# A change to a kernel

A Trainium2 kernel in raw Bass. Each change is traced through the code before it is run; then its result is given, and at the end why.

## The inputs

From the reference program:

~~~python
kernel_name = 'mk_adj_preln_d2_adj_r2_819f32'
~~~

The reference program's inputs, by name, type and shape:

~~~text
x: float32 [3327, 256]
adj: float32 [3327, 3327]
L0_gnn_W1: float32 [256, 64]
L0_gnn_W2: float32 [64, 64]
L0_gnn_W3: float32 [256, 64]
L0_gnn_U1: float32 [2, 256, 256]
L0_gnn_U2: float32 [2, 256, 256]
L0_gnn_U3: float32 [2, 256, 256]
L0_gnn_gamma: float32 [256]
L0_gnn_beta: float32 [256]
L1_gnn_weight: float32 [256, 256]
L1_gnn_bias: float32 [256]
L1_gnn_node_w: float32 [256, 1]
L1_gnn_edge_w: float32 [256, 256]
~~~

## The kernel

This version passes the check below. Parts that the changes do not touch are left out, as marked.

~~~python
from contextlib import ExitStack
import numpy as np
import concourse.bass as bass
from concourse import mybir
ALU = mybir.AluOpType
ACT = mybir.ActivationFunctionType
F32 = mybir.dt.float32
F16 = mybir.dt.float16
BF16 = mybir.dt.bfloat16
I8 = mybir.dt.int8
AX = mybir.AxisListType
P = 128
N = 3327
NT = -(-N // P)
NPAD = NT * P
D = 256
DA = 64
KC = D // P
HALF = NT // 2
CH = 512
NCH = -(-N // CH)
NPAIR = NT // 2
GRP = 4
NGRP = -(-NT // GRP)
EPS = 1e-5
P_NUC = 0.9
NEG_BIG = -9000000000000000.0
BISECT = 19
LOG_STEP = 8.0
LEAST = 0.9 * (1 - P_NUC) / N
HROW = D + 1 + NT
TRIPLES = -(-NT // 3)
BEATS = 2 * BISECT + 2
LAST = TRIPLES - 1
FIRST_PART = 10
APART = 14
HALVES = 8 * NT // LAST
MARGIN = 2.0 ** -19
PIECES = (0, 7, 14, 20, 26)
NPIECE = len(PIECES) - 1
class Own:
    def __init__(self, eng, sem):
        self.eng, self.sem, self.base, self.n = eng, sem, 0, 0
    def start(self, base):
        self.base, self.n = base, 0
    def link(self, ins):
        self.n += 1
        ins.then_inc(self.sem, 1)
        self.eng.wait_ge(self.sem, self.base + self.n)
def chunk_width(c):
    return min(CH, N - c * CH)
def group_blocks(q):
    return range(GRP * q, min(GRP * q + GRP, NT))
def program(nc, x, adjT, adjR, W1T, W2, W3, U1, U2, U3, gamma, beta, weight, bias, node_w, edge_w, ident_in, out):
    with ExitStack() as ctx:
        def scratch(name, shape):
            return nc.dram_tensor(name, shape, F32, kind="Internal").ap()
# ... lines 58 to 63 left out
        psum = [ctx.enter_context(nc.psum_tensor(f"bank{b}", [P, CH], F32)) for b in range(8)]
        def sb_in(stack):
            return lambda name, shape, dt: stack.enter_context(nc.sbuf_tensor(name, shape, dt))
        def sem_in(stack):
            held = []
            def sem(name):
                held.append(stack.enter_context(nc.semaphore(name)))
                return held[-1]
            def cleared():
                with nc.Block() as block:
                    @block.gpsimd
                    def _(pool):
                        for s in held:
                            pool.sem_clear(s)
            return sem, cleared
        sb = sb_in(ctx)
        ident = sb("ident", [P, P], F32)
        rinv = sb("rinv", [P, NT], F32)
        cinv = sb("cinv", [P, NT], F32)
        csum = sb("csum", [P, NT], F32)
        with ExitStack() as l0:
            sb0 = sb_in(l0)
            later = [sb0(n, [P, NPAD], F16) for n in ("qs1", "kh1", "kl1")]
            with ExitStack() as s0:
                sbs = sb_in(s0)
                qs, kh2, kl2 = (sbs(n, [P, NPAD], F16) for n in ("qs0", "kh0", "kl0"))
                wq2 = sbs("wq2", [P, KC, P], F32)
                wk2 = sbs("wk2", [P, KC, P], F32)
                hb = sbs("hb", [P, NT, HROW], F32)
                phase_h(nc, sem_in, psum, sb_in, locals())
                layer_step(nc, sem_in, psum, sb_in, 0, (qs, kh2, kl2), hb, hb, locals())
            with ExitStack() as s1:
                sbs = sb_in(s1)
                x2 = sbs("x2", [P, NT, 2 * D], F32)
                xab = sbs("xab", [P, NT, D], F32)
                layer_step(nc, sem_in, psum, sb_in, 1, later, x2, xab, locals())
        with ExitStack() as l1:
            sb1 = sb_in(l1)
            hth = sb1("hth", [P, KC, NPAD], F16)
            htl = sb1("htl", [P, KC, NPAD], F16)
            sup = sb1("sup", [P, NT, 2 * D], F16)
            natt_in = sb1("natt_in", [P, NT], F32)
            adj = sb1("e_adj", [P, 3, NPAD], F32)
            adj_in = [l1.enter_context(nc.semaphore(f"e_adj_in{i}")) for i in range(3)]
            phase_mid(nc, sem_in, psum, sb_in, locals())
            phase_edges(nc, sem_in, psum, sb_in, locals())
def phase_h(nc, sem_in, psum, sb_in, env):
    x, W1T, W2, W3, ident_in = env["x"], env["W1T"], env["W2"], env["W3"], env["ident_in"]
    ident, hb = env["ident"], env["hb"]
    qs, kh2, kl2, wq2, wk2 = (env[n] for n in ("qs", "kh2", "kl2", "wq2", "wk2"))
    BATCH = (0, 2, 6, 10, 14, 18, 22, 26)
    NB = len(BATCH) - 1
    psW, psX, psK = psum[0], psum[1:4], psum[4:8]
    with ExitStack() as c:
# ... lines 118 to 128 left out
        S = {n: sem("h_" + n) for n in (
# ... lines 130 to 135 left out
            def load(i):
                tiles = slice(BATCH[i], BATCH[i + 1])
                sp.dma_start(xs[:, tiles, :], x[:, tiles, :]).then_inc(x_in[i], 16)
# ... lines 139 to 149 left out
        def _(pool):
# ... lines 151 to 164 left out
            def keep(t):
                pool.wait_ge(S["q_high"], t + 1)
                nc.gpsimd.tensor_copy(qs[0:DA, t * P:(t + 1) * P], q16[0:DA, t % 4, :]).then_inc(S["q_kept"], 1)
            own.link(nc.gpsimd.memset(power[:], -0.5))
            for i in range(NB + 2):
# ... lines 170 to 175 left out
        def _(dve):
            own = Own(dve, S["own_dve"])
            def statistics(i):
                dve.wait_ge(x_in[i], 16)
                for t in range(BATCH[i], BATCH[i + 1]):
                    own.link(nc.vector.bn_stats(stat[:, t], xs[:, t]))
                for t in range(BATCH[i], BATCH[i + 1]):
                    nc.vector.bn_aggr(mv[:, t], stat[:, t]).then_inc(S["moments"], 1)
            def low_parts(t):
                cols = slice(t * P, (t + 1) * P)
                dve.wait_ge(S["k_high"], t + 1)
                dve.wait_ge(S["q_high"], t + 1)
                nc.vector.tensor_tensor(kl2[:, cols], psK[t % 4][:, 0:P], kh2[:, cols], ALU.subtract)
                nc.vector.tensor_tensor(qs[DA:P, cols], psK[t % 4][DA:P, P:2 * P], q16[DA:P, t % 4, :], ALU.subtract).then_inc(S["qk_low"], 1)
            statistics(0)
            statistics(1)
# ... lines 192 to 199 left out
        def _(act):
            def positive(t):
                batch = next(i for i in range(NB) if BATCH[i + 1] > t)
                act.wait_ge(S["roots_ready"], batch + 1)
                nc.scalar.activation(hb[:, t, 0:D], xs[:, t], ACT.Relu, scale=inv[:, t:t + 1], bias=nmr[:, t:t + 1]).then_inc(S["h_ready"], 1)
            def columns(t):
                act.wait_ge(S["xt_done"], t + 1)
                if t >= 2:
                    act.wait_ge(S["qk_done"], t - 1)
                nc.scalar.activation(xT[:, t % 2], psX[t % 3][:, 0:D].rearrange("p (c n) -> p c n", c=KC), ACT.Copy).then_inc(S["xt_ready"], 1)
            def high_parts(t):
                act.wait_ge(S["qk_done"], t + 1)
                nc.scalar.activation(kh2[:, t * P:(t + 1) * P], psK[t % 4][:, 0:P], ACT.Copy).then_inc(S["k_high"], 1)
                if t >= 4:
                    act.wait_ge(S["qk_low"], t - 3)
                    act.wait_ge(S["q_kept"], t - 3)
                nc.scalar.activation(q16[:, t % 4, :], psK[t % 4][:, P:2 * P], ACT.Copy).then_inc(S["q_high"], 1)
            act.wait_ge(S["w12_done"], 1)
            for half in range(2):
# ... lines 219 to 228 left out
        def _(pe):
            def turn(t):
                pe.wait_ge(S["h_ready"], t + 1)
                if t >= 3:
                    pe.wait_ge(S["xt_ready"], t - 2)
                for k in range(KC):
                    last = nc.tensor.transpose(psX[t % 3][:, k * P:(k + 1) * P], hb[:, t, k * P:(k + 1) * P], ident[:])
                last.then_inc(S["xt_done"], 1)
            def project(t):
                pe.wait_ge(S["xt_ready"], t + 1)
                if t >= 4:
                    pe.wait_ge(S["qk_low"], t - 3)
                for n, w in enumerate((wk2, wq2)):
                    for k in range(KC):
                        last = nc.tensor.matmul(psK[t % 4][:, n * P:(n + 1) * P], w[:, k, :], xT[:, t % 2, k, :], start=(k == 0), stop=(k == KC - 1))
                last.then_inc(S["qk_done"], 1)
            pe.wait_ge(S["w12_in"], 32)
            for k in range(KC):
# ... lines 247 to 257 left out
def due(b, start, stop, count):
    def before(x):
        return min(max(x - start, 0), stop - start) * count // (stop - start)
    return range(before(b), before(b + 1))
def roles(g):
    return [r for r in (0, 1, 2) if 3 * g + r < NT]
def load_order(g):
    return [r for r in ((1, 0) if g == LAST else (2, 0, 1)) if r in roles(g)]
def home(g, r):
    return 3 * (g % 2) + (2 - r if g == LAST else (r + g // 2) % 3)
def rate(it):
    if it + 1 < BISECT:
        up = 2.0 ** (LOG_STEP / 2 ** (it + 1))
        return up, 1.0 / up
    return 1.0 - MARGIN, 2.0 ** (-LOG_STEP / 2 ** it) * (1.0 - MARGIN)
def layer_step(nc, sem_in, psum, sb_in, s, qk, s_op, a_op, env):
# ... lines 274 to 277 left out
    SW = D * (s + 1)
    SN = SW + (1 - s)
    SX = NT if s == 0 else 0
    tag = f"s{s}_"
    NSLAB = 2 if s else 3
    RSX, RXA = (1, 2) if s else (6, 3)
    TURN, STRIDE = 21, 5
    psL, psT, psA, psS = psum[0:2], psum[2:4], psum[4:6], psum[6:8]
    LOADS = [(g, r) for g in range(TRIPLES) for r in load_order(g)]
    DONE = [(g, r) for g in range(TRIPLES) for r in roles(g)]
    USES = []
    ITEMS = ("turn", "su", "zu", "qk") if s == 0 else ()
# ... lines 290 to 295 left out
    PLACE = {use: v for v, use in enumerate(USES)}
    def sweeps(g, b):
        return [HALVES * g + h for h in due(b, 12 if s == 1 and g == 0 else 3, BEATS - 1, HALVES)] if g < LAST else []
    SWEPT = {}
    for g in range(LAST):
        for b in range(BEATS):
            for h in sweeps(g, b):
                if h % (2 * NPIECE) == 2 * NPIECE - 1:
                    beat = (g, b + 3) if b + 3 < 2 * BISECT else (g + 1, b + 3 - 2 * BISECT)
                    SWEPT.setdefault(beat, []).append(h // (2 * NPIECE))
    with ExitStack() as c:
# ... lines 307 to 312 left out
        wT = sb(tag + "wT", [P, 2, CH], F32)
        sx_out = sb(tag + "sx_out", [P, RSX, SW], F32)
        xa_out = sb(tag + "xa_out", [P, RXA, D], F32)
        mx = sb(tag + "mx", [P, 6, NCH], F32)
        nb, Z, target, mid, hit, mass, kept, rk = (
            sb(tag + n, [P, 6], F32) for n in ("nb", "Z", "target", "mid", "hit", "mass", "kept", "rk"))
        cnt, gap, base, over, sgn, fac, mean = (sb(tag + n, [P, 1], F32) for n in ("cnt", "gap", "base", "over", "sgn", "fac", "mean"))
        u12 = sb(tag + "u12", [P, KC, 2 * D], F32)
        S = {n: sem(tag + n) for n in (
            "lg_done", "lg_free", "nb_ready", "exp_done", "w_ready", "rk_ready", "tr_done", "ev_done", "ax_done",
            "acc_free", "slab_used", "sa_free", "rows_zero", "a_eval", "a_begun", "a_base", "a_over", "a_sgn", "a_fac", "a_mid",
            "weights")}
        if s == 0:
            strip = sb("strip", [P, 2, 7 * P], F32)
            strip_in = [sem(f"strip_in{i}") for i in range(2)]
            parts = sb("parts", [P, NT, 1 + NT], F32)
            u3 = sb("s0_u3", [P, KC, 2 * D], F32)
            xT = sb("s0_xT", [P, 2 * KC, P], F32)
            su_out = sb("s0_su_out", [P, 2 * D], F32)
            zu_out = sb("s0_zu_out", [P, 2 * D], F32)
            q16 = sb("s0_q16", [P, P], F16)
            wq2, wk2 = env["wq2"], env["wk2"]
            qs1, kh1, kl1 = env["later"]
            S.update({n: sem(tag + n) for n in (
                "col_done", "csum_done", "rsum_ready", "rinv_ready", "turned", "xt_ready", "xt_stored", "su_done", "su_taken", "su_stored",
                "zu_done", "zu_taken", "zu_stored", "qk_done", "k_high", "q_high", "qk_low", "q_kept")})
        else:
            xT = sb("s1_xT", [P, 2, D], F32)
            xt_in = [sem(f"s1_xt_in{i}") for i in range(2)]
            x2_in = [sem(f"s1_x2_in{i}") for i in range(NPIECE)]
            S.update({n: sem(tag + n) for n in ("xab_in", "sx_stored", "c_own", "cinv_ready", "x2_ready")})
            xa_stored = [sem(f"{tag}xa_stored{i}") for i in range(2)]
        slab_in = [sem(f"{tag}slab_in{i}") for i in range(NSLAB)]
        mass_done = [sem(f"{tag}mass{r}") for r in range(2)]
        begun, mid_ready, hit_ready = ([sem(f"{tag}{n}{r}") for r in range(2)] for n in ("begun", "mid", "hit"))
        def st(t, g, r):
            k = 3 * (g % 2) + r
            return t[:, k:k + 1]
        def row(g, r):
            return rows[:, home(g, r), 0:N]
        def w2d(ap):
            return ap.rearrange("(c p) n -> p c n", p=P)
        def bank_of(kind, i):
            return psT[PLACE[kind, i] % 2]
        c.callback(cleared)
        block = c.enter_context(nc.Block())
        @block.sync
        def _(sp):
            def strips(i):
                t, p = divmod(i, NPIECE)
                n = PIECES[p + 1] - PIECES[p]
                if i >= NSLAB:
                    sp.wait_ge(S["slab_used"], i - NSLAB + 1)
                sp.dma_start(slab[:, i % NSLAB, 0:n, :], adjT[t, :, PIECES[p]:PIECES[p + 1], :]).then_inc(slab_in[i % NSLAB], 16)
                if s == 0:
                    if i >= 2:
                        sp.wait_ge(S["slab_used"], i - 1)
                    sp.dma_start(strip[:, i % 2, 0:n * P], adjR[t, :, PIECES[p] * P:PIECES[p + 1] * P]).then_inc(strip_in[i % 2], 16)
                elif p == 0:
                    if t >= 2:
                        sp.wait_ge(S["slab_used"], NPIECE * (t - 1))
                    sp.dma_start(xT[:, t % 2], sxT_d[t]).then_inc(xt_in[t % 2], 16)
            if s == 1:
                for p in range(NPIECE):
                    tiles = slice(PIECES[p], PIECES[p + 1])
                    sp.dma_start(s_op[:, tiles, :], su_d[tiles].rearrange("t p d -> p t d")).then_inc(x2_in[p], 16)
            for i in range(NSLAB):
                strips(i)
            sp.dma_start(u12[:, :, 0:D], w2d(U1[1 - s])).then_inc(S["weights"], 16)
            sp.dma_start(u12[:, :, D:2 * D], w2d(U2[1 - s])).then_inc(S["weights"], 16)
            if s == 0:
                for k in range(2):
                    sp.dma_start(u3[:, :, k * D:(k + 1) * D], w2d(U3[k])).then_inc(S["weights"], 16)
            else:
                sp.dma_start(a_op[:], zu_d[:, :, D:2 * D].rearrange("t p d -> p t d")).then_inc(S["xab_in"], 16)
            for i in range(NSLAB, NPIECE * NT):
                strips(i)
        @block.gpsimd
        def _(pool):
            if s == 0:
                for t in range(NT):
                    pool.wait_ge(S["q_high"], t + 1)
                    nc.gpsimd.tensor_copy(qs1[0:DA, t * P:(t + 1) * P], q16[0:DA, :]).then_inc(S["q_kept"], 1)
        @block.scalar
        def _(act):
            def exponent(l):
                g, r = LOADS[l]
                act.wait_ge(S["nb_ready"], l + 1)
                nc.scalar.activation(row(g, r), row(g, r), ACT.Exp, bias=st(nb, g, r),
                                     accum_out=st(Z, g, r)).then_inc(S["exp_done"], 1)
            def begin(g, r):
                act.wait_ge(S["exp_done"], LOADS.index((g, r)) + 1)
                nc.scalar.activation(st(target, g, 2), st(Z, g, r), ACT.Copy, scale=2.0 * P_NUC).then_inc(S["a_begun"], 1)
                nc.scalar.activation(st(mid, g, 2), st(Z, g, r), ACT.Copy, scale=-LEAST * 2.0 ** LOG_STEP).then_inc(S["a_begun"], 1)
                act.wait_ge(S["a_begun"], 2 * (g + 1))
            def sides(g, it):
                up, down = rate(it)
                last = -1.0 if it + 1 == BISECT else 1.0
                nc.scalar.activation(base[:], st(mid, g, 2), ACT.Identity, scale=float(N), bias=st(target, g, 2)).then_inc(S["a_base"], 1)
                nc.scalar.activation(fac[:], st(mid, g, 2), ACT.Copy, scale=last * (down - up) / 2).then_inc(S["a_fac"], 1)
                nc.scalar.activation(mean[:], st(mid, g, 2), ACT.Copy, scale=last * (down + up) / 2).then_inc(S["a_fac"], 1)
            def above(g, n):
                act.wait_ge(S["a_base"], n + 1)
                act.wait_ge(S["a_eval"], 2 * n + 1)
                nc.scalar.activation(over[:], cnt[:], ACT.Identity, scale=st(mid, g, 2), bias=base[:]).then_inc(S["a_over"], 1)
            def settle(g, n):
                act.wait_ge(S["a_over"], n + 1)
                act.wait_ge(S["a_eval"], 2 * n + 2)
                nc.scalar.activation(sgn[:], gap[:], ACT.Sign, scale=-2.0, bias=over[:]).then_inc(S["a_sgn"], 1)
                act.wait_ge(S["a_sgn"], n + 1)
                act.wait_ge(S["a_fac"], 2 * n + 2)
                nc.scalar.activation(st(mid, g, 2), sgn[:], ACT.Identity, scale=fac[:], bias=mean[:]).then_inc(S["a_mid"], 1)
                act.wait_ge(S["a_mid"], n + 1)
            def evacuate(n):
                w = P * len(group_blocks(n % NGRP))
                act.wait_ge(S["tr_done"], n + 1)
                if n >= 2:
                    act.wait_ge(S["ax_done"], n - 1)
                nc.scalar.activation(wT[:, n % 2, 0:w], bank_of("quad", n)[:, 0:w], ACT.Copy).then_inc(S["ev_done"], 1)
            def attended(f):
                act.wait_ge(S["ax_done"], NGRP * (f + 1))
                act.wait_ge(S["rk_ready"], f + 1)
                if s == 0 and f >= RXA:
                    act.wait_ge(S["turned"], f - RXA + 1)
                if s == 1 and f >= RXA:
                    act.wait_ge(xa_stored[f % 2], 16 * (f // 2))
                nc.scalar.activation(xa_out[:, f % RXA], psA[f % 2][:, 0:D], ACT.Copy, scale=rk[:, f % 6:f % 6 + 1]).then_inc(S["acc_free"], 1)
                if s == 1:
                    act.wait_ge(S["acc_free"], f + 1)
                    act.dma_start(xa_d[f], xa_out[:, f % 2]).then_inc(xa_stored[f % 2], 16)
            def swept(t):
                act.wait_ge(S["slab_used"], NPIECE * (t + 1))
                if s == 0 and t >= RSX:
                    act.wait_ge(S["turned"], t - RSX + 1)
                if s == 1 and t >= 1:
                    act.wait_ge(S["sx_stored"], 16 * t)
                if s == 0:
                    nc.scalar.activation(parts[:, t, :], psS[t % 2][:, D:SN + NT], ACT.Copy).then_inc(S["col_done"], 1)
                nc.scalar.activation(sx_out[:, t % RSX], psS[t % 2][:, 0:SW], ACT.Copy).then_inc(S["sa_free"], 1)
                if s == 1:
                    act.wait_ge(S["sa_free"], t + 1)
                    act.dma_start(sx_d[t], sx_out[:, 0]).then_inc(S["sx_stored"], 16)
            def columns(t):
                act.wait_ge(S["turned"], t + 1)
                if t >= 1:
                    act.wait_ge(S["qk_done"], t)
                    act.wait_ge(S["xt_stored"], 16 * t)
                nc.scalar.activation(xT[:], bank_of("turn", t).rearrange("p (c n) -> p c n", n=P), ACT.Copy).then_inc(S["xt_ready"], 1)
            def send_columns(t):
                act.wait_ge(S["xt_ready"], t + 1)
                act.dma_start(sxT_d[t], flat(xT[:, 0:KC, :])).then_inc(S["xt_stored"], 16)
            def mixed(t):
                act.wait_ge(S["su_done"], t + 1)
                act.wait_ge(S["rinv_ready"], t // 3 + 1)
                if t >= 1:
                    act.wait_ge(S["su_stored"], 16 * t)
                nc.scalar.activation(su_out[:, 0:D], bank_of("su", t)[:, 0:D], ACT.Copy, scale=rinv[:, t:t + 1]).then_inc(S["su_taken"], 1)
                nc.scalar.activation(su_out[:, D:2 * D], bank_of("su", t)[:, D:2 * D], ACT.Copy).then_inc(S["su_taken"], 1)
            def send_mixed(t):
                act.wait_ge(S["su_taken"], 2 * (t + 1))
                act.dma_start(su_d[t], su_out[:]).then_inc(S["su_stored"], 16)
            def mixed_attended(t):
                act.wait_ge(S["zu_done"], t + 1)
                if t >= 1:
                    act.wait_ge(S["zu_stored"], 16 * t)
                nc.scalar.activation(zu_out[:], bank_of("zu", t)[:], ACT.Copy).then_inc(S["zu_taken"], 1)
            def send_attended(t):
                act.wait_ge(S["zu_taken"], t + 1)
                act.dma_start(zu_d[t], zu_out[:]).then_inc(S["zu_stored"], 16)
            def high_parts(t):
                act.wait_ge(S["qk_done"], t + 1)
                nc.scalar.activation(kh1[:, t * P:(t + 1) * P], bank_of("qk", t)[:, 0:P], ACT.Copy).then_inc(S["k_high"], 1)
                if t >= 1:
                    act.wait_ge(S["qk_low"], t)
                    act.wait_ge(S["q_kept"], t)
                nc.scalar.activation(q16[:], bank_of("qk", t)[:, P:2 * P], ACT.Copy).then_inc(S["q_high"], 1)
            def item(t, after):
                if after == 1:
# ... lines 491 to 501 left out
            def beats(g, h):
                if g == LAST:
                    return (2 * h, 2 * h + 1) if h <= NGRP + 3 else (h + NGRP + 4,)
                return (h,)
# ... lines 506 to 522 left out
            def fill_end(r, b):
                t = 3 * LAST + r
                for q in due(b, 1, 1 + NGRP, NGRP):
                    evacuate(NGRP * t + q)
                if b == 9:
                    attended(t)
                if s == 0:
                    item(t, b - 9)
            act.wait_ge(S["rows_zero"], 1)
            for l in range(3):
                exponent(l)
            for g in range(TRIPLES):
                r, rounds = (1, FIRST_PART) if g == LAST else (2, BISECT)
                begin(g, r)
                for it in range(rounds):
                    n = BISECT * g + it
                    nc.scalar.activation(adump[:], row(g, r), ACT.Sign, bias=st(mid, g, 2), accum_out=cnt[:]).then_inc(S["a_eval"], 1)
                    sides(g, it)
                    for b in beats(g, 2 * it):
                        fill(g, b)
                    above(g, n)
                    act.wait_ge(S["a_eval"], 2 * n + 1)
                    nc.scalar.activation(adump[:], row(g, r), ACT.Relu, bias=st(mid, g, 2), accum_out=gap[:]).then_inc(S["a_eval"], 1)
                    for b in beats(g, 2 * it + 1):
                        fill(g, b)
                    settle(g, n)
            for b in range(2 * FIRST_PART + NGRP + 4, 2 * BISECT):
                fill(LAST, b)
            for r in roles(LAST):
                for b in range(APART + 1):
                    fill_end(r, b)
            if s == 0:
                for n in ("xt_stored", "su_stored", "zu_stored"):
                    act.wait_ge(S[n], 16 * NT)
            else:
                act.wait_ge(S["sx_stored"], 16 * NT)
                for i in range(2):
                    act.wait_ge(xa_stored[i], 16 * (NT // 2))
        @block.vector
        def _(dve):
            def take(n):
                l, ch = divmod(n, NCH)
                g, r = LOADS[l]
                w = chunk_width(ch)
                if ch == 0 and g >= 2:
                    old = next(q for q in roles(g - 2) if home(g - 2, q) == home(g, r))
                    dve.wait_ge(S["tr_done"], NGRP * (3 * (g - 2) + old + 1))
                dve.wait_ge(S["lg_done"], n + 1)
                nc.vector.tensor_scalar(rows[:, home(g, r), ch * CH:ch * CH + w], psL[n % 2][:, 0:w], 1.0, None, ALU.mult, ALU.max,
                                        accum_out=mx[:, home(g, r), ch:ch + 1]).then_inc(S["lg_free"], 1)
            def highest(l):
                g, r = LOADS[l]
                dve.wait_ge(S["lg_free"], NCH * (l + 1))
                nc.vector.tensor_reduce(st(nb, g, r), mx[:, home(g, r)], AX.X, ALU.max, negate=True).then_inc(S["nb_ready"], 1)
            def begin(g, r):
                dve.wait_ge(S["exp_done"], LOADS.index((g, r)) + 1)
                nc.vector.tensor_scalar(st(target, g, r), st(Z, g, r), P_NUC, None, ALU.mult).then_inc(begun[r], 1)
                nc.vector.tensor_scalar(st(mid, g, r), st(Z, g, r), LEAST * 2.0 ** LOG_STEP, None, ALU.mult).then_inc(begun[r], 1)
            def evaluate(g, it, r):
                n = BISECT * g + it
                if it == 0:
                    dve.wait_ge(begun[r], 2 * (g + 1))
                else:
                    dve.wait_ge(mid_ready[r], n)
                if n + r >= 1:
                    dve.wait_ge(mass_done[1 - r], n + r)
                nc.vector.scalar_tensor_tensor(out=dump[:], in0=row(g, r), scalar=st(mid, g, r), in1=row(g, r),
                                               op0=ALU.is_gt, op1=ALU.mult, accum_out=st(mass, g, r)).then_inc(mass_done[r], 1)
            def judge(g, it, r):
                n = BISECT * g + it
                up, down = rate(it)
                dve.wait_ge(mass_done[r], n + 1)
                nc.vector.tensor_scalar(st(hit, g, r), st(mass, g, r), st(target, g, r), up - down, ALU.is_ge, ALU.mult).then_inc(hit_ready[r], 1)
            def move(g, it, r):
                n = BISECT * g + it
                dve.wait_ge(hit_ready[r], n + 1)
                nc.vector.tensor_scalar(st(mid, g, r), st(hit, g, r), rate(it)[1], st(mid, g, r), ALU.add, ALU.mult).then_inc(mid_ready[r], 1)
            def alone(it):
                n = BISECT * LAST + it
                if it == 0:
                    dve.wait_ge(begun[0], 2 * (LAST + 1))
                    dve.wait_ge(mass_done[1], n)
                else:
                    dve.wait_ge(mid_ready[0], n)
                nc.vector.scalar_tensor_tensor(out=dump[:], in0=row(LAST, 0), scalar=st(mid, LAST, 0), in1=row(LAST, 0),
                                               op0=ALU.is_gt, op1=ALU.mult, accum_out=st(mass, LAST, 0)).then_inc(mass_done[0], 1)
                judge(LAST, it, 0)
                move(LAST, it, 0)
            def take_over():
                dve.wait_ge(S["a_mid"], BISECT * LAST + FIRST_PART)
                nc.vector.tensor_scalar(st(target, LAST, 1), st(Z, LAST, 1), P_NUC, None, ALU.mult).then_inc(begun[1], 1)
                nc.vector.tensor_scalar(st(mid, LAST, 1), st(mid, LAST, 2), -1.0, None, ALU.mult).then_inc(mid_ready[1], 1)
# ... lines 615 to 628 left out
            def cut(g, r):
                f = 3 * g + r
                if r == 2:
                    dve.wait_ge(S["a_mid"], BISECT * (g + 1))
                elif (g, r) == (LAST, 1):
                    dve.wait_ge(mid_ready[1], BISECT * TRIPLES - FIRST_PART + 1)
                else:
                    dve.wait_ge(mid_ready[r], BISECT * (g + 1))
                nc.vector.scalar_tensor_tensor(out=row(g, r), in0=row(g, r), scalar=st(mid, g, r), in1=row(g, r),
                                               op0=ALU.is_gt, op1=ALU.mult,
                                               accum_out=kept[:, f % 6:f % 6 + 1]).then_inc(S["w_ready"], 1)
            def scale(f):
                dve.wait_ge(S["w_ready"], f + 1)
                if f >= 6:
                    dve.wait_ge(S["acc_free"], f - 5)
                nc.vector.reciprocal(rk[:, f % 6:f % 6 + 1], kept[:, f % 6:f % 6 + 1]).then_inc(S["rk_ready"], 1)
            def row_sums(g):
                n = len(roles(g))
                dve.wait_ge(S["col_done"], 3 * g + n)
                nc.vector.tensor_scalar(parts[:, 3 * g:3 * g + n, 0], parts[:, 3 * g:3 * g + n, 0], 1e-12, None, ALU.max).then_inc(S["rsum_ready"], 1)
            def row_rates(g):
                n = len(roles(g))
                dve.wait_ge(S["rsum_ready"], g + 1)
                nc.vector.reciprocal(rinv[:, 3 * g:3 * g + n], parts[:, 3 * g:3 * g + n, 0]).then_inc(S["rinv_ready"], 1)
            def low_parts(t):
                cols = slice(t * P, (t + 1) * P)
                dve.wait_ge(S["k_high"], t + 1)
                dve.wait_ge(S["q_high"], t + 1)
                nc.vector.tensor_tensor(kl1[:, cols], bank_of("qk", t)[:, 0:P], kh1[:, cols], ALU.subtract)
                nc.vector.tensor_tensor(qs1[DA:P, cols], bank_of("qk", t)[DA:P, P:2 * P], q16[DA:P, :], ALU.subtract).then_inc(S["qk_low"], 1)
            def column_rates():
                nc.vector.tensor_scalar(csum[:], csum[:], 1.0, None, ALU.add).then_inc(S["c_own"], 1)
                dve.wait_ge(S["c_own"], 1)
                nc.vector.tensor_scalar(csum[:], csum[:], 1e-12, None, ALU.max).then_inc(S["c_own"], 1)
                dve.wait_ge(S["c_own"], 2)
                nc.vector.reciprocal(cinv[:], csum[:]).then_inc(S["cinv_ready"], 1)
            def scale_operand(p):
                n = PIECES[p + 1] - PIECES[p]
                dve.wait_ge(S["cinv_ready"], 1)
                dve.wait_ge(x2_in[p], 16)
                back = s_op[:, PIECES[p]:PIECES[p + 1], D:2 * D]
                nc.vector.tensor_tensor(back, back, cinv[:, PIECES[p]:PIECES[p + 1]].unsqueeze(2).to_broadcast([P, n, D]),
                                        ALU.mult).then_inc(S["x2_ready"], 1)
            nc.vector.memset(rows[:, :, N:NPAD], 0.0).then_inc(S["rows_zero"], 1)
            if s == 1:
                column_rates()
            for n in range(3 * NCH):
                take(n)
                if n % NCH == NCH - 1:
                    highest(n // NCH)
            def between(g, b):
                if g >= 1 and b == 2:
                    cut(g - 1, 2)
                if g >= 1 and b == 3:
                    for q in roles(g - 1):
                        scale(3 * (g - 1) + q)
                if s == 0 and g >= 1:
                    if b == 10:
                        row_sums(g - 1)
                    if b == 11:
                        row_rates(g - 1)
                    for q in roles(g - 1):
                        if b == TURN + STRIDE * q + 6:
                            low_parts(3 * (g - 1) + q)
                if s == 1 and g == 0:
                    for p in range(NPIECE):
                        if b == 2 + 3 * p:
                            scale_operand(p)
                if g + 1 < TRIPLES:
                    loads = len(roles(g + 1))
                    start = 35 - 9 * loads
                    for n in due(b - 1, start, 35, NCH * loads):
                        if n % NCH == NCH - 1:
                            highest(3 * (g + 1) + n // NCH)
                    for n in due(b, start, 35, NCH * loads):
                        take(3 * NCH * (g + 1) + n)
            for g in range(LAST):
                for r in range(2):
                    begin(g, r)
                for it in range(BISECT):
                    for r in range(2):
                        evaluate(g, it, r)
                        if it + r >= 1:
                            move(g, it + r - 1, 1 - r)
                        judge(g, it, r)
                        between(g, 2 * it + r)
                cut(g, 0)
                move(g, BISECT - 1, 1)
                cut(g, 1)
            begin(LAST, 0)
            for e in range(2 * BISECT - FIRST_PART):
                if e < BISECT:
                    alone(e)
                else:
                    go_on(FIRST_PART + e - BISECT)
                if e == 2:
                    cut(LAST - 1, 2)
                    for q in roles(LAST - 1):
                        scale(3 * (LAST - 1) + q)
                if s == 0 and e == 8:
                    row_sums(LAST - 1)
                    row_sums(LAST)
                if s == 0 and e == 9:
                    row_rates(LAST - 1)
                    row_rates(LAST)
                if e == BISECT - 1:
                    cut(LAST, 0)
                    scale(3 * LAST)
                    take_over()
                if s == 0 and e in (17, 19, 21):
                    low_parts(3 * (LAST - 1) + (e - 17) // 2)
                if s == 0 and e == 23:
                    nc.vector.tensor_reduce(csum[:], parts[:, :, 1:1 + NT].rearrange("p t j -> p j t"), AX.X, ALU.add).then_inc(S["csum_done"], 1)
                if s == 0 and e == 26:
                    low_parts(3 * LAST)
            cut(LAST, 1)
# ... lines 745 to 748 left out
        def _(pe):
            def logits(n):
                l, ch = divmod(n, NCH)
                g, r = LOADS[l]
                t = 3 * g + r
                w = chunk_width(ch)
                if n >= 2:
                    pe.wait_ge(S["lg_free"], n - 1)
                cols = slice(ch * CH, ch * CH + w)
                lhs = qs[:, t * P:(t + 1) * P]
                nc.tensor.matmul(psL[n % 2][:, 0:w], lhs, kh2[:, cols], start=True, stop=False)
                nc.tensor.matmul(psL[n % 2][:, 0:w], lhs, kl2[:, cols], start=False, stop=True).then_inc(S["lg_done"], 1)
# ... lines 761 to 789 left out
            def claim(kind, i):
                v = PLACE[kind, i]
                if v >= 2:
# ... lines 793 to 795 left out
                    if old == "turn":
                        pe.wait_ge(S["xt_ready"], j + 1)
                    if old == "su":
                        pe.wait_ge(S["su_taken"], 2 * (j + 1))
                    if old == "zu":
                        pe.wait_ge(S["zu_taken"], j + 1)
                    if old == "qk":
                        pe.wait_ge(S["qk_low"], j + 1)
                return psT[v % 2]
            def transposes(n):
                f, q = divmod(n, NGRP)
                g, r = DONE[f]
                if q == 0:
                    pe.wait_ge(S["w_ready"], f + 1)
                bank = claim("quad", n)
                for k, j in enumerate(group_blocks(q)):
                    ins = nc.tensor.transpose(bank[:, k * P:(k + 1) * P], rows[:, home(g, r), j * P:(j + 1) * P], ident[:])
                ins.then_inc(S["tr_done"], 1)
            def attend(n):
                f, q = divmod(n, NGRP)
                if q == 0 and f >= 2:
                    pe.wait_ge(S["acc_free"], f - 1)
                if s == 1 and n == 0:
                    pe.wait_ge(S["xab_in"], 16)
                pe.wait_ge(S["ev_done"], n + 1)
                for k, j in enumerate(group_blocks(q)):
                    ins = nc.tensor.matmul(psA[f % 2][:, 0:D], wT[:, n % 2, k * P:(k + 1) * P], a_op[:, j, 0:D],
                                           start=(j == 0), stop=(j == NT - 1))
                ins.then_inc(S["ax_done"], 1)
            def turn(t):
                pe.wait_ge(S["sa_free"], t + 1)
                pe.wait_ge(S["acc_free"], t + 1)
                bank = claim("turn", t)
                for k in range(KC):
                    nc.tensor.transpose(bank[:, k * P:(k + 1) * P], sx_out[:, t % RSX, k * P:(k + 1) * P], ident[:])
                for k in range(KC):
                    ins = nc.tensor.transpose(bank[:, (KC + k) * P:(KC + k + 1) * P], xa_out[:, t % RXA, k * P:(k + 1) * P], ident[:])
                ins.then_inc(S["turned"], 1)
            def mix_swept(t):
                if t == 0:
                    pe.wait_ge(S["weights"], 64)
                pe.wait_ge(S["xt_ready"], t + 1)
                bank = claim("su", t)
                for k in range(KC):
                    ins = nc.tensor.matmul(bank[:], xT[:, k, :], u12[:, k, :], start=(k == 0), stop=(k == KC - 1))
                ins.then_inc(S["su_done"], 1)
            def mix_attended(t):
                bank = claim("zu", t)
                nc.tensor.matmul(bank[:], xT[:, KC, :], u3[:, 0, :], start=True, stop=False)
                nc.tensor.matmul(bank[:, 0:D], ident[:], s_op[:, t, 0:D], start=False, stop=False, skip_group_check=True)
                nc.tensor.matmul(bank[:], xT[:, KC + 1, :], u3[:, 1, :], start=False, stop=True).then_inc(S["zu_done"], 1)
            def project(t):
                bank = claim("qk", t)
                for n, w in enumerate((wk2, wq2)):
                    for k in range(KC):
                        ins = nc.tensor.matmul(bank[:, n * P:(n + 1) * P], w[:, k, :], xT[:, KC + k, :], start=(k == 0), stop=(k == KC - 1))
                ins.then_inc(S["qk_done"], 1)
            pe.wait_ge(S["rows_zero"], 1)
            for n in range(3 * NCH):
                logits(n)
            def item(t, after):
                if after == 0:
                    turn(t)
                if after == 2:
                    mix_swept(t)
                if after == 3:
                    mix_attended(t)
                if after == 4:
                    project(t)
# ... lines 865 to 891 left out
def flat(ap):
    return ap.rearrange("p a d -> p (a d)")
def phase_mid(nc, sem_in, psum, sb_in, env):
# ... lines 895 to 897 left out
    LAG = 3
    RING = 8
    CELLS = 3
    psH, psR = psum[0:4], psum[4:8]
    with ExitStack() as c:
# ... lines 903 to 920 left out
        S = {n: sem("m_" + n) for n in (
# ... lines 922 to 926 left out
        def _(sp):
            def w2d(ap):
                return ap.rearrange("(c p) n -> p c n", p=P)
            def load(t):
                u = t % RING
                sp.dma_start(tin[:, u, 0:2, :].rearrange("p a d -> p (a d)"), sx_d[t]).then_inc(t_in[u], 16)
                sp.dma_start(tin[:, u, 2, :], xa_d[t]).then_inc(t_in[u], 16)
                sp.dma_start(tin[:, u, 3, :], zu_d[t, :, 0:D]).then_inc(t_in[u], 16)
                sp.dma_start(tin[:, u, 4, :], env["x"][:, t, :]).then_inc(t_in[u], 16)
            load(0)
            load(1)
            sp.dma_start(gam[:], env["gamma"]).then_inc(S["norm_in"], 16)
            sp.dma_start(bet[:], env["beta"]).then_inc(S["norm_in"], 16)
            for t in range(2, RING):
                load(t)
            sp.dma_start(ew[:], w2d(env["edge_w"])).then_inc(S["weights"], 16)
            sp.dma_start(wt[:], w2d(env["weight"])).then_inc(S["weights"], 16)
            sp.dma_start(nw[:, :, 0], env["node_w"]).then_inc(S["weights"], 16)
            for t in range(NT):
                sp.wait_ge(S["x1_ready"], t + 1)
# ... lines 947 to 949 left out
                if t in (6, 10, 14):
                    k = (t - 6) // 4
                    sp.dma_start(env["adj"][:, k], env["adjR"][k]).then_inc(env["adj_in"][k], 16)
            for u in range(6):
                sp.wait_ge(x1_stored[u], 16 * len(range(u, NT, 6)))
        @block.gpsimd
        def _(pool):
            own = Own(pool, S["own_pool"])
            def side_sums(t):
                u = t % RING
                pool.wait_ge(t_in[u], 64 * (t // RING + 1))
                nc.gpsimd.tensor_tensor(tin[:, u, 3], tin[:, u, 3], tin[:, u, 2], ALU.add).then_inc(S["sum_ready"], 1)
                if t == 0:
                    pool.wait_ge(S["norm_in"], 32)
                nc.gpsimd.tensor_tensor(tin[:, u, 4], tin[:, u, 4], bet[:], ALU.add).then_inc(S["sum_ready"], 1)
            def inverse_roots(i):
                k = i % CELLS
                pool.wait_ge(S["moments"], 4 * i + 2 if i < NPAIR else 4 * NPAIR)
                if i >= CELLS:
                    pool.wait_ge(S["h2_ready"], 2 * (i - CELLS))
# ... lines 970 to 991 left out
            def add_up(t):
                u, k = t % 4, t % RING
                dve.wait_ge(t_in[k], 64 * (t // RING + 1))
                dve.wait_ge(S["sum_ready"], 2 * t + 1)
                own.link(nc.vector.scalar_tensor_tensor(out=y[:, u], in0=tin[:, k, 0], scalar=rinv[:, t:t + 1], in1=tin[:, k, 3],
                                                        op0=ALU.mult, op1=ALU.add))
                nc.vector.scalar_tensor_tensor(out=y[:, u], in0=tin[:, k, 1], scalar=cinv[:, t:t + 1], in1=y[:, u],
                                               op0=ALU.mult, op1=ALU.add).then_inc(S["y_ready"], 1)
            def statistics(v, m, w):
                for k in range(2):
                    own.link(nc.vector.bn_stats(stat[:, w + k], v[:, m + k]))
            def moments(i, w):
                for k in range(2):
                    nc.vector.bn_aggr(mv[:, i % CELLS, w + k], stat[:, w + k]).then_inc(S["moments"], 1)
            def normalize(t):
                i, k = divmod(t, 2)
                u, m, cell = t % 4, t % 6, i % CELLS
                own.link(nc.vector.scalar_tensor_tensor(out=y[:, u], in0=y[:, u], scalar=mv[:, cell, k, 0:1], in1=gam[:],
                                                        op0=ALU.subtract, op1=ALU.mult))
                dve.wait_ge(S["sum_ready"], 2 * t + 2)
                if t >= 6:
                    dve.wait_ge(x1_stored[m], 16 * (t // 6))
                    dve.wait_ge(S["h2_ready"], t - 5)
                nc.vector.scalar_tensor_tensor(out=x1[:, m], in0=y[:, u], scalar=inv[:, cell, k:k + 1], in1=tin[:, t % RING, 4],
                                               op0=ALU.mult, op1=ALU.add).then_inc(S["x1_ready"], 1)
            def low_parts(t):
                cols = slice(t * P, (t + 1) * P)
                dve.wait_ge(S["hi_ready"], 2 * (t + 1))
                nc.vector.tensor_tensor(htl[:, :, cols], psR[t % 4][:, 0:D].rearrange("p (c n) -> p c n", c=KC), hth[:, :, cols], ALU.subtract)
                nc.vector.tensor_tensor(sup[:, t, D:2 * D], psR[t % 4][:, D:2 * D], sup[:, t, 0:D], ALU.subtract)
                nc.vector.tensor_copy(natt_in[:, t:t + 1], psH[t % 4][:, D:D + 1]).then_inc(S["pr_taken"], 1)
# ... lines 1023 to 1044 left out
            def positive(t):
                i, k = divmod(t, 2)
                cell = (i + 1) % CELLS
                act.wait_ge(S["roots_ready"], i + 2)
                if t >= 4:
                    act.wait_ge(S["ht_done"], t - 3)
                nc.scalar.activation(h2[:, t % 4], x1[:, t % 6], ACT.Relu, scale=inv[:, cell, 2 + k:3 + k],
                                     bias=nmr[:, cell, 2 + k:3 + k]).then_inc(S["h2_ready"], 1)
            def columns(t):
                act.wait_ge(S["ht_done"], t + 1)
                if t >= 4:
                    act.wait_ge(S["pr_done"], t - 3)
                nc.scalar.activation(hT[:, t % 4], psH[t % 4][:, 0:D].rearrange("p (c n) -> p c n", c=KC), ACT.Copy).then_inc(S["ht_ready"], 1)
            def high_parts(t):
                cols = slice(t * P, (t + 1) * P)
                act.wait_ge(S["pr_done"], t + 1)
                nc.scalar.activation(hth[:, :, cols], psR[t % 4][:, 0:D].rearrange("p (c n) -> p c n", c=KC), ACT.Copy).then_inc(S["hi_ready"], 1)
                nc.scalar.activation(sup[:, t, 0:D], psR[t % 4][:, D:2 * D], ACT.Copy).then_inc(S["hi_ready"], 1)
# ... lines 1063 to 1071 left out
            def turn(t):
                pe.wait_ge(S["h2_ready"], t + 1)
                if t >= 4:
                    pe.wait_ge(S["pr_taken"], t - 3)
                for k in range(KC):
                    last = nc.tensor.transpose(psH[t % 4][:, k * P:(k + 1) * P], h2[:, t % 4, k * P:(k + 1) * P], ident[:])
                last.then_inc(S["ht_done"], 1)
# ... lines 1079 to 1097 left out
def phase_edges(nc, sem_in, psum, sb_in, env):
# ... lines 1099 to 1102 left out
    AHEAD = 2
    with ExitStack() as c:
# ... lines 1105 to 1118 left out
        S = {n: sem("e_" + n) for n in (
# ... lines 1120 to 1125 left out
        def _(sp):
            for t in range(2):
                sp.dma_start(xr[:, t], x1_d[:, t, :]).then_inc(xr_in[t], 16)
            sp.dma_start(bias[:], env["bias"]).then_inc(S["bias_in"], 16)
            for t in range(NT - 3):
                sp.wait_ge(S["w_ready"], t + 1)
                sp.dma_start(adj[:, t % 3], adjR[t + 3]).then_inc(adj_in[t % 3], 16)
# ... lines 1133 to 1151 left out
            def exponent(t):
                act.wait_ge(S["nb_ready"], t + 1)
                nc.scalar.activation(em[:, t % 3, 0:N], em[:, t % 3, 0:N], ACT.Exp, bias=nb[:, t % 3:t % 3 + 1],
                                     accum_out=den[:, t % 3:t % 3 + 1]).then_inc(S["exp_done"], 1)
            def store(t):
                act.wait_ge(S["out_ready"], t + 1)
                act.dma_start(out[:, t, :], o[:, t % 2]).then_inc(stored[t % 2], 16)
                if t + 2 < NT:
                    act.dma_start(xr[:, t % 2], x1_d[:, t + 2, :]).then_inc(xr_in[t % 2], 16)
# ... lines 1161 to 1181 left out
            def penalty(t):
                dve.wait_ge(adj_in[t % 3], 16 * (t // 3 + 1))
                if t >= 2:
                    dve.wait_ge(S["lg_free"], NCH * (t - 1))
                nc.vector.tensor_scalar(pen[:, t % 2, 0:N], adj[:, t % 3, 0:N], 0.0, NEG_BIG, ALU.is_le, ALU.mult).then_inc(S["pen_ready"], 1)
            def take(t, ch):
                n = NCH * t + ch
                w = chunk_width(ch)
                if ch == 0 and t >= 3:
                    dve.wait_ge(S["tr_done"], NGRP * (t - 2))
                dve.wait_ge(S["lg_done"], n + 1)
                if ch == 0:
                    dve.wait_ge(S["pen_ready"], t + 1)
                cols = slice(ch * CH, ch * CH + w)
                nc.vector.tensor_tensor(em[:, t % 3, cols], psL[n % 2][:, 0:w], pen[:, t % 2, cols], ALU.add).then_inc(S["lg_free"], 1)
            def highest(t):
                dve.wait_ge(S["lg_free"], NCH * (t + 1))
                nc.vector.tensor_reduce(nb[:, t % 3:t % 3 + 1], em[:, t % 3, 0:N], AX.X, ALU.max, negate=True).then_inc(S["nb_ready"], 1)
            def finish(t):
                u = t % 2
                nc.vector.reciprocal(fac[:, u:u + 1], den[:, t % 3:t % 3 + 1]).then_inc(S["fac_ready"], 1)
                dve.wait_ge(S["fac_ready"], 2 * t + 1)
                nc.vector.tensor_scalar(fac[:, u:u + 1], fac[:, u:u + 1], natt[:, t:t + 1], None, ALU.mult).then_inc(S["fac_ready"], 1)
                if t >= 2:
                    dve.wait_ge(stored[u], 16 * (t // 2))
                dve.wait_ge(S["ax_done"], NGRP * (t + 1))
                dve.wait_ge(S["fac_ready"], 2 * t + 2)
                dve.wait_ge(S["xr_ready"], t + 1)
                nc.vector.scalar_tensor_tensor(out=o[:, u], in0=psA[u][:, 0:D], scalar=fac[:, u:u + 1], in1=xr[:, u],
                                               op0=ALU.mult, op1=ALU.add).then_inc(S["out_ready"], 1)
# ... lines 1212 to 1250 left out
            def scores(t, ch):
                n = NCH * t + ch
                w = chunk_width(ch)
                rows, cols = slice(t * P, (t + 1) * P), slice(ch * CH, ch * CH + w)
                if n >= 2:
                    pe.wait_ge(S["lg_free"], n - 1)
                bank = psL[n % 2][:, 0:w]
                for i, (lhs, rhs) in enumerate(((hth, hth), (hth, htl), (htl, hth))):
                    for k in range(KC):
                        ins = nc.tensor.matmul(bank, lhs[:, k, rows], rhs[:, k, cols], start=(i + k == 0), stop=(i + k == 3))
                ins.then_inc(S["lg_done"], 1)
            def transposes(t, q):
                n = NGRP * t + q
                if q == 0:
                    pe.wait_ge(S["w_ready"], t + 1)
                if n >= 4:
                    pe.wait_ge(S["lo_done"], n - 3)
                for k, j in enumerate(group_blocks(q)):
                    ins = nc.tensor.transpose(psT[n % 4][:, k * P:(k + 1) * P], em[:, t % 3, j * P:(j + 1) * P], ident[:])
                ins.then_inc(S["tr_done"], 1)
            def attend(t, q):
                n = NGRP * t + q
                if q == 0 and t >= 2:
                    pe.wait_ge(S["out_ready"], t - 1)
                pe.wait_ge(S["lo_done"], n + 1)
                acc = psA[t % 2][:, 0:D]
                for k, j in enumerate(group_blocks(q)):
                    blk = slice(k * P, (k + 1) * P)
                    nc.tensor.matmul(acc, wh[:, n % 4, blk], sup[:, j, 0:D], start=(j == 0), stop=False)
                    nc.tensor.matmul(acc, wh[:, n % 4, blk], sup[:, j, D:2 * D], start=False, stop=False)
                    ins = nc.tensor.matmul(acc, wl[:, n % 4, blk], sup[:, j, 0:D], start=False, stop=(j == NT - 1))
                ins.then_inc(S["ax_done"], 1)
# ... lines 1283 to 1294 left out
_OUT = (P, NT, D)
def kernel(**inputs):
# ... lines 1297 to 1303 left out
    def wide(v):
        return np.ascontiguousarray(np.broadcast_to(v[None, :], (P, v.shape[0])))
# ... lines 1306 to 1318 left out
    args = {k: nc.dram_tensor(k + "_dram", v.shape, mybir.dt.from_np(v.dtype), kind="ExternalInput").ap() for k, v in arrays.items()}
    out = nc.dram_tensor("out_dram", _OUT, F32, kind="ExternalOutput").ap()
# ... lines 1321 to 1325 left out
~~~

## The check

Each version is built for the chip and then run in the instruction-level simulator with its race detector on. The run must end, and the outputs must be finite and agree with the reference within bounds. A version can fail by a data race, a semaphore race, a deadlock, NaN or inf, wrong values, a read of memory that it has not written, or a refusal by the build. The simulator fills memory that was never written with NaN and refuses most reads of bytes that still belong to an earlier tile.

## Change 1, to the kernel above

~~~diff
--- before.py
+++ after.py
@@ -84,6 +84,7 @@
         with ExitStack() as l0:
             sb0 = sb_in(l0)
             later = [sb0(n, [P, NPAD], F16) for n in ("qs1", "kh1", "kl1")]
+            kept_in = {n: l0.enter_context(nc.semaphore("s0_" + n)) for n in ("xt_stored", "su_stored", "zu_stored")}
             with ExitStack() as s0:
                 sbs = sb_in(s0)
                 qs, kh2, kl2 = (sbs(n, [P, NPAD], F16) for n in ("qs0", "kh0", "kl0"))
@@ -331,11 +332,12 @@
             su_out = sb("s0_su_out", [P, 2 * D], F32)
             zu_out = sb("s0_zu_out", [P, 2 * D], F32)
             q16 = sb("s0_q16", [P, P], F16)
+            S.update(env["kept_in"])
             wq2, wk2 = env["wq2"], env["wk2"]
             qs1, kh1, kl1 = env["later"]
             S.update({n: sem(tag + n) for n in (
-                "col_done", "csum_done", "rsum_ready", "rinv_ready", "turned", "xt_ready", "xt_stored", "su_done", "su_taken", "su_stored",
-                "zu_done", "zu_taken", "zu_stored", "qk_done", "k_high", "q_high", "qk_low", "q_kept")})
+                "col_done", "csum_done", "rsum_ready", "rinv_ready", "turned", "xt_ready", "su_done", "su_taken",
+                "zu_done", "zu_taken", "qk_done", "k_high", "q_high", "qk_low", "q_kept")})
         else:
             xT = sb("s1_xT", [P, 2, D], F32)
             xt_in = [sem(f"s1_xt_in{i}") for i in range(2)]
@@ -373,6 +375,8 @@
                         sp.wait_ge(S["slab_used"], NPIECE * (t - 1))
                     sp.dma_start(xT[:, t % 2], sxT_d[t]).then_inc(xt_in[t % 2], 16)
             if s == 1:
+                for n in ("xt_stored", "su_stored", "zu_stored"):
+                    sp.wait_ge(env["kept_in"][n], 16 * NT)
                 for p in range(NPIECE):
                     tiles = slice(PIECES[p], PIECES[p + 1])
                     sp.dma_start(s_op[:, tiles, :], su_d[tiles].rearrange("t p d -> p t d")).then_inc(x2_in[p], 16)
@@ -551,10 +555,7 @@
             for r in roles(LAST):
                 for b in range(APART + 1):
                     fill_end(r, b)
-            if s == 0:
-                for n in ("xt_stored", "su_stored", "zu_stored"):
-                    act.wait_ge(S[n], 16 * NT)
-            else:
+            if s == 1:
                 act.wait_ge(S["sx_stored"], 16 * NT)
                 for i in range(2):
                     act.wait_ge(xa_stored[i], 16 * (NT // 2))
@@ -703,10 +704,11 @@
                     for n in due(b, start, 35, NCH * loads):
                         take(3 * NCH * (g + 1) + n)
             for g in range(LAST):
-                for r in range(2):
-                    begin(g, r)
+                begin(g, 0)
                 for it in range(BISECT):
                     for r in range(2):
+                        if it == 0 and r == 1:
+                            begin(g, 1)
                         evaluate(g, it, r)
                         if it + r >= 1:
                             move(g, it + r - 1, 1 - r)
~~~

### Trace

1. Hunks, in order.
   - `program`: three semaphores `s0_xt_stored`, `s0_su_stored` and `s0_zu_stored` come straight from `nc.semaphore` on stack `l0`.
   - `layer_step`, s == 0: `S.update(env["kept_in"])`, and the same three names leave the `sem(...)` list.
   - `sync`, s == 1: three waits for `16 * NT` ahead of the `su_d` loads.
   - `scalar` tail, s == 0: the three waits for `16 * NT` are removed.
   - `vector`: `begin(g, 1)` moves from before the bisection to just before `evaluate(g, 0, 1)`.

2. Names and counts. `env` is `locals()` of `program`, taken after `kept_in` is bound, so the key exists. NT = ceil(3327/128) = 26, and each semaphore receives one 16 per tile, so 416 is reachable. `columns(t)` waits for 16*t before rewriting `xT`. For t = 1 that is 16, for t = 13 it is 208, for t = 25 it is 400. `mixed` and `mixed_attended` do the same. No two stores share a semaphore in flight. All 26 stores are issued in block s0, so SP's waits in block s1 can be met: no deadlock here.

3. DRAM reads. Do all readers of `su_d`, `zu_d` and `sxT_d` come after SP's waits? In layer 1 the `x2` loads, the `a_op` load and the `xT` loads all sit on SP after the three waits. `phase_mid` reads `zu_d` on SP as well, later still. The Trainium skill's DMA page says that only the full completion count orders a dependent DMA, and 416 is the full count. The DRAM side closes.

4. SBUF under the last stores. With the tail waits gone, the t = 25 stores may still read `xT[:, 0:KC, :]`, `su_out` and `zu_out` after layer 0's tiles are released. Who writes those bytes in layer 1? Offsets are relative to the end of `later`, with U for `rows` and the two dumps (their lines are unseen, so U is taken as equal in both layers, and `slab` as fp32).
   - Layer 0: 51448 (stack s0) + 10752 slab + 4096 wT + 6144 sx_out + 3072 xa_out + 388 small tiles + 4096 u12 + 7168 strip + 2808 parts + 4096 u3 = 94068. `xT` is 94068..96116, its stored half 94068..95092, `su_out` ..98164, `zu_out` ..100212.
   - Layer 1: 79872 + 7168 slab + 4096 wT + 2048 sx_out = 93184. `xa_out` is 93184..95232, `mx` starts at 95232, `u12` is 95620..99716, `xT` ..101764.

5. Writers over those ranges. `u12` and the layer-1 `xT` are filled by SP DMAs issued after the 416 waits. `xa_out` is written by `attended(0)`, which waits for `ax_done`. PE reaches `ax_done` only after `pe.wait_ge(S["xab_in"], 16)`, and that DMA also follows SP's waits. `mx` is written by the vector engine in `take(0)`, with no link to SP, and it begins 140 bytes past the stored half. With tight packing this closes. If sizes were rounded up to 32 bytes, the stored half would reach 95392 and `mx` would lie under it. The padding is not printed, so this stays a possible race, not a shown one.

6. The moved `begin(g, 1)`. The first trip is now `begin(0,0)`, `evaluate(0,0,0)`, `judge(0,0,0)`, `between(0,0)`, `begin(0,1)`, `evaluate(0,0,1)`. The last needs `begun[1]` at 2, and both increments are just ahead. Does anything read `st(mid, g, 1)` or `st(target, g, 1)` earlier? `evaluate(g,0,0)` and `judge(g,0,0)` touch r = 0 only, and `move(g,0,0)` comes after `evaluate(g,0,1)`. For g = 4 the count is 10, for g = 7 it is 16; LAST = 8 uses `take_over`, untouched. Slot k = 3*(g%2)+1 was last used by g-2, whose cut is long past. `between(g,0)` takes nothing, since `due` starts at 8. Waiting later for `exp_done` only loosens the order. Harmless.

7. Clearing of the new semaphores. Every phase semaphore is made by `sem(name)`, which appends to `held`. `c.callback(cleared)` runs `pool.sem_clear(s)` over `held` before the stack gives those semaphores back. The three in `kept_in` bypass `held`. Who clears them? `l0` has no callback and the diff adds none, so each stands at 416 when `l0` closes.

8. Who may receive them next? Directly after `l0`, `program` enters `l1` and makes `adj_in = [l1.enter_context(nc.semaphore(f"e_adj_in{i}")) for i in range(3)]`: three raw semaphores, the first allocated after three were released. The layer semaphores held between have all been released too. Before the change, everything released had been cleared. Now `e_adj_in0..2`, or some later `m_` or `e_` semaphore, can inherit 416. Only an allocator that avoids these numbers would escape, and its policy is not printed; the clear-before-release scheme of `sem_in` exists for reuse.

9. Effect with `e_adj_in` on the old numbers. `phase_mid` adds 16 to each at t = 6, 10 and 14, giving 432. In `phase_edges`, `penalty(0)` waits for 16, `penalty(3)` for 32, and `penalty(25)` on `adj_in[1]` for 16*9 = 144. All lie below 416, so each wait is already met by layer 0's store increments. `penalty(3)` reads `adj[:, 0]`, refilled by `sp.dma_start(adj[:, t % 3], adjR[t + 3])`, with nothing left to hold it for the data. A wait that increments of another purpose can meet may be a semaphore race; stale `adj` rows and a data race can follow behind it. If an `m_` semaphore inherits instead, its waits fail the same way, earlier.

10. Weighing. DRAM ordering, the SBUF overlap under tight packing and the moved `begin` close on quoted lines. The `mx` overlap depends on unseen padding. The uncleared release is visible in the printed code and affects every schedule once a number is reused. The forecast is a semaphore race, met where a later phase waits on an inherited 416; the remaining chance of a pass rests on the allocator never handing those three numbers out again, or clearing them itself.

Verdict before the run: it fails with a semaphore race (chance of passing: 35 in 100).

### Result

The version failed with a data race.

~~~text
RaceCondition: Single-core race (core 0)
WRITE(s1_mx) without proper synchronization with prior op READ(s0_xT) that updates s0_xt_stored to 416, but this WRITE only waited on s0_xt_stored >= 400. The prior op is SDMA packets on HWDGE queue of Activation (qActDynamicHW) engines 0,1,2,3,4,5,6,7,8,9,10,11,12,13,14,15 (#75 on engine 0).
Prior Instruction I-5525 : ACT DMACopy wait:S[s0_xt_ready]>=26 out=[dt.float32@sxT_d_set+819200:[[256, 128], [1, 256]]] in=[dt.float32@s0_xT_set:[[512, 128], [1, 256]]] queue=qActDynamicHW mode=Copy oob_is_err=True cce_op=AluOpType.bypass single_packet=False ant_dge_precooked=True  update:S[s0_xt_stored]+=16
Current Instruction I-17122 : DVE TensorScalarPtr wait:S[s1_lg_done]>=1 out=[dt.float32@s1_rows_set+6656:[[19968, 128], [1, 512]], dt.float32@s1_mx_set+14:[[42, 128], [1, 1]]] in=[dt.float32@bank0_set:[[512, 128], [1, 512]], 1] op0=AluOpType.mult reverse0=False op1=AluOpType.max reverse1=False apply_transpose=False is_tensor_scalar_addr=False is_scalar_tensor_tensor=False is_tensor_tensor_scan=False negate_second_output=False  update:S[s1_lg_free]++1
~~~

## Why change 1 failed

Another version passed the same check. Against the failing version:

~~~diff
--- before.py
+++ after.py
@@ -670,6 +670,9 @@
                 back = s_op[:, PIECES[p]:PIECES[p + 1], D:2 * D]
                 nc.vector.tensor_tensor(back, back, cinv[:, PIECES[p]:PIECES[p + 1]].unsqueeze(2).to_broadcast([P, n, D]),
                                         ALU.mult).then_inc(S["x2_ready"], 1)
+            if s == 1:
+                for n in ("xt_stored", "su_stored", "zu_stored"):
+                    dve.wait_ge(env["kept_in"][n], 16 * NT)
             nc.vector.memset(rows[:, :, N:NPAD], 0.0).then_inc(S["rows_zero"], 1)
             if s == 1:
                 column_rates()
~~~

The deleted tail waits `act.wait_ge(S[n], 16 * NT)` were what told every engine that layer 0's last stores had finished reading SBUF. Apart from SP's new wait in layer 1, the strongest wait left on that semaphore is in `columns(t)`, `act.wait_ge(S["xt_stored"], 16 * t)`, which gives 400 at t = 25. The store from `send_columns(25)` raises it to 416.

The change puts waits for 416 only on SP. In layer 1, `take(0)` on the vector engine depends on logits, not on SP's loads. Its `accum_out=mx[:, home(g, r), ch:ch + 1]` has home(0, 2) = 2, element 2 * 7 = 14, as printed in I-17122. That byte range lies under the half of `s0_xT` read by I-5525.

The rule follows from the message: the reuse must be ordered after the old read, as a wait for the count that the old reader posts would do. The DMA page agrees that only the full count shows completion.

The added `dve.wait_ge(env["kept_in"][n], 16 * NT)` precedes the memset that raises `rows_zero`. PE and ACT wait for `rows_zero`, so they are ordered too. This cures the race.

On a chip nothing orders that read before the overwrite, so corrupted `sxT_d` is possible. The store is issued well before the block ends, so a hit is unlikely in time; not run.

The trace in hindsight. Step 5 found the exact pair and let it go: "With tight packing this closes". Tight packing was assumed. Its own alternative, sizes rounded up to 32 bytes, puts the stored half at 94368..95392, while the write lands at 95232 + 56 = 95288, inside it. That rounding fits the message, though the allocator's rule is not printed. Step 5 had already established that `take(0)` has "no link to SP". An ordering gap that only a 140-byte margin covers should have ranked first.

Steps 7 to 9 built the forecast on released semaphores being reissued at 416. That the three bypass `held` is true, but reuse with the old value was assumed. The passing version keeps `kept_in` exactly so and passes, so that fault did not show in the simulator; the chip is not run. Step 10 therefore ranked the two suspicions the wrong way round. Steps 2, 3 and 6 hold.

To carry over. When a completion wait moves from a phase's end to one engine of the next phase, check every other engine's first writes into the freed SBUF for a path to that wait, and do not let a margin of a few bytes from an assumed packing stand in for it.
